# A change to a kernel

A Trainium2 kernel in raw Bass for eight cores. Each change is traced through the code before it is run; then its result is given, and at the end why.

## The inputs

The reference program's inputs, by name, type and shape, before any split over the cores:

~~~text
x: float32 [64, 128, 128]
ctx_1024: float32 [64, 120, 128]
_lenS2: int32 [64]
L0_attn_wq: float32 [128, 128]
L0_attn_wk: float32 [128, 128]
L0_attn_wv: float32 [128, 128]
L0_attn_out_w: float32 [128, 128]
L0_attn_out_b: float32 [128]
L0_xattn_W: float32 [128, 128]
L0_xattn_b: float32 [128]
L0_ffn_router_w: float32 [16, 128]
L0_ffn_bias: float32 [16]
L0_ffn_gate_w: float32 [16, 128, 128]
L0_ffn_up_w: float32 [16, 128, 128]
L0_ffn_down_w: float32 [16, 128, 128]
L0_ffn_sh_gate_w: float32 [128, 256]
L0_ffn_sh_up_w: float32 [128, 256]
L0_ffn_sh_down_w: float32 [256, 128]
~~~

## The kernel

This version passes the check below. Parts that the changes do not touch are left out, as marked.

~~~python
from contextlib import ExitStack
import concourse.bass as bass
from concourse import mybir
F32 = mybir.dt.float32
F32R = mybir.dt.float32r
BF16 = mybir.dt.bfloat16
I32 = mybir.dt.int32
ALU = mybir.AluOpType
ACT = mybir.ActivationFunctionType
AX = mybir.AxisListType
CORES = 8
BATCH, SEQ, DM = 64 // CORES, 128, 128
KEYS = 120
HEADS, HD = 16, 8
NB = 4
W = NB * SEQ
CHUNKS = BATCH // NB
QB = 2
QW = QB * SEQ
QUARTERS = BATCH // QB
QUARTER_UNITS = QB * 4
HU = 4
UB = HEADS // HU
UNITS = BATCH * UB
EXPERTS, GROUPS, PICKED_GROUPS, PICKED = 16, 4, 2, 4
EPG = EXPERTS // GROUPS
SHARED = 2
ALL_E = EXPERTS + SHARED
TILE = 128 // HU
VC = HD + 1
PAIRS = [(0, 0), (0, 1), (1, 0), (1, 1), (0, 2), (2, 0)]
PARTS = 3
MASK_ROWS = SEQ // 2
ROW_GROUPS = len(PAIRS) + 1
BIAS_GROUP = len(PAIRS)
ROWS = MASK_ROWS + ROW_GROUPS * HD
FILLS = 2
EPS = 1e-5
ROUTE_SCALE = 2.5
XSCALE = float(DM) ** -0.5
SENTINEL, TAKEN = -3e38, 3e38
NEG = -1.0e13
EXPERT_ORDER = [EXPERTS, *range(EXPERTS), EXPERTS + 1]
WARM = 15
BUFFERS = 3
BY_CHOICE = 4
FIRST_Q, FIRST_K = 384, 256
THIRDS = 3
PIECES = 3
def steps(table):
    return [(name, int(i)) for name, i in (step.split(".") for step in table.split())]
TENSOR_ORDER = steps("""
# ... lines 53 to 62 left out
VECTOR_ORDER = steps("""
# ... lines 64 to 70 left out
SCALAR_ORDER = steps("""
# ... lines 72 to 79 left out
POOL_ORDER = steps("""
# ... lines 81 to 87 left out
SECOND = [i >= ALL_E and i % 2 for i in range(CHUNKS * ALL_E)]
def count(name, order, step):
    return sum(done == name for done, _ in order[:order.index(step)])
class Signals:
    def __init__(self, nc, ctx):
        def sem(name):
            return ctx.enter_context(nc.semaphore(name))
# ... lines 95 to 108 left out
        self.s_ps, self.mx_ok, self.t_ps = sem("s_ps"), sem("mx_ok"), sem("t_ps")
        self.mt_ps, self.nm_hi, self.nm_ok, self.nm_in = sem("mt_ps"), sem("nm_hi"), sem("nm_ok"), [sem(f"nm_in{g}") for g in range(2)]
        self.p_ok, self.pv_ps = sem("p_ok"), sem("pv_ps")
# ... lines 112 to 119 left out
        self.r_ps, self.r_ok, self.comb_ok = sem("r_ps"), sem("r_ok"), sem("comb_ok")
        self.h_ps, self.u_ps, self.th_ok, self.a_ok = sem("h_ps"), sem("u_ps"), sem("th_ok"), sem("a_ok")
        self.g_ok, self.y_ps, self.ys_ok, self.acc_ok, self.out_ok = sem("g_ok"), sem("y_ps"), sem("ys_ok"), sem("acc_ok"), sem("out_ok")
        self.dve_step, self.len_ok, self.twice_ok, self.eps_ok, self.rs_ok, self.of_head_ok, self.mk_ok, self.last_ok = sem("dve_step"), sem("len_ok"), sem("twice_ok"), sem("eps_ok"), sem("rs_ok"), sem("of_head_ok"), sem("mk_ok"), sem("last_ok")
Q_COLS = ("ident", "wq", "wqs", "cosq", "sinq")
K_COLS = ("wk", "wks", "cosk", "sink", "wv")
LATE_COLS = ("wo", "wx", "rw", "kpos", "qpos", "before_g", "of_high")
WIDTH = {"rw": EXPERTS, "kpos": KEYS, "qpos": 1, "of_high": 1, "before_g": GROUPS * GROUPS}
def columns(tile, names):
    parts, at = [], 0
    for name in names:
        parts.append(tile[:, at:at + WIDTH.get(name, 128)])
        at += WIDTH.get(name, 128)
    return parts
def width(names):
    return sum(WIDTH.get(name, 128) for name in names)
def decoder(nc, x, ctxT, lens, q_side, k_side, late, rows, gate, up, down, mask_rows, bias_rows, out):
# ... lines 137 to 139 left out
    with ctx:
        def sb(name, shape, dt=F32):
            return ctx.enter_context(nc.sbuf_tensor(name, shape, dt))
        def ps(name):
            return ctx.enter_context(nc.psum_tensor(name, [128, W], F32))
# ... lines 145 to 152 left out
        with nc.sbuf_tensor("gate_raw", [DM, ALL_E, 128], F32) as gate_raw, nc.sbuf_tensor("up_raw", [DM, ALL_E, 128], F32) as up_raw:
            pass
        gate_l, up_l = sb("gate_l", [DM, ALL_E, 128], F32R), sb("up_l", [DM, ALL_E, 128], F32R)
        gate_h, up_h = sb("gate_h", [DM, ALL_E, 128], F32R), sb("up_h", [DM, ALL_E, 128], F32R)
        w_d = sb("w_d", [128, ALL_E, DM])
        mhalf, mone = sb("mhalf", [128, QB]), sb("mone", [128, 1])
        xl = sb("xl", [SEQ, BATCH, DM])
        xb = xl
        stats1, mv1 = sb("stats1", [128, 2, QB, 6]), sb("mv1", [128, 2, QB, 2])
        rstd1 = sb("rstd1", [128, 2, QB])
        xn1, xn1T = sb("xn1", [SEQ, NB, DM]), sb("xn1T", [DM, CHUNKS, W])
        rope_b = sb("rope_b", [128, QW])
        qr, kr = sb("qr", [128, W]), sb("kr", [128, W])
        split = sb("split", [128, 2, 2 * PARTS, QW], BF16)
        stack_sb = [sb(f"stacks{c}", [128, HEADS, 2, QW], BF16) for c in range(BUFFERS)]
        stacks = [stack_sb[h % BUFFERS] for h in range(QUARTERS)]
        Qs, Ks = [t[:, :, 0] for t in stacks], [t[:, :, 1] for t in stacks]
        mask_sb = sb("mask_sb", [MASK_ROWS, 2, SEQ], BF16)
        Vs = sb("Vs", [SEQ, CHUNKS, NB, HEADS, VC])
        mx = sb("mx", [128, 2, 2 * HEADS])
        high = sb("high", [2 * HEADS, 2, SEQ], BF16)
        nm = sb("nm", [128, 2, SEQ], BF16)
        of_head = sb("of_head", [128, HEADS], BF16)
        PT = sb("PT", [128, 2, W])
        ctxs = sb("ctxs", [DM, BATCH, KEYS])
        len_i, len_f = sb("len_i", [128, BATCH], I32), sb("len_f", [128, BATCH])
        kmask, qmask = sb("kmask", [128, BATCH, KEYS]), sb("qmask", [128, BATCH])
        VWs = sb("VWs", [KEYS, CHUNKS, W])
        Uc = sb("Uc", [128, W])
        rsum, at, atT = sb("rsum", [128, 2, HEADS]), sb("at", [SEQ, 2, DM]), sb("atT", [DM, 2, SEQ])
        x1, xw = sb("x1", [SEQ, BATCH, DM]), sb("xw", [SEQ, BATCH, DM])
        x2 = xw
        stats, mv, rstd = sb("stats", [128, 2, 6]), sb("mv", [128, 2, 2]), sb("rstd", [128, 2])
        xn2, xn2T = sb("xn2", [SEQ, 2, DM]), sb("xn2T", [DM, 2, SEQ])
        sm, sd, smax = sb("sm", [SEQ, 2, KEYS]), sb("sd", [SEQ, 2, KEYS]), sb("smax", [128, 2])
        P2, P2T = sb("P2", [SEQ, 2, KEYS]), sb("P2T", [KEYS, 2, SEQ])
        sum2, rsum2 = sb("sum2", [128, 2]), sb("rsum2", [128, 2])
        xn3 = x1
        x3T = xn1
        x3h, x3l = sb("x3h", [DM, CHUNKS, W], F32R), sb("x3l", [DM, CHUNKS, W], F32R)
        rth, rex = sb("rth", [128, NB, EXPERTS]), sb("rex", [128, NB, EXPERTS])
        score = sb("score", [128, NB, EXPERTS])
        choice, picked = sb("choice", [128, NB, EXPERTS + PICKED]), sb("picked", [128, NB, EXPERTS + PICKED])
        top = sb("top", [128, NB, 2 * PICKED])
        comb = sb("comb", [128, CHUNKS, NB, EXPERTS])
        top_a, top_b = sb("top_a", [128, NB, GROUPS, 2]), sb("top_b", [128, NB, GROUPS, 2])
        gsum, gsec, glow = (sb(n, [128, NB, GROUPS]) for n in ("gsum", "gsec", "glow"))
        grank, gsel, gfill = (sb(n, [128, NB, GROUPS]) for n in ("grank", "gsel", "gfill"))
        gcmp, geq = sb("gcmp", [128, NB, GROUPS, GROUPS]), sb("geq", [128, NB, GROUPS, GROUPS])
        tsum, trec = sb("tsum", [128, NB]), sb("trec", [128, NB])
        th = sb("th", [128, 2, W])
        gb = xn1T
        act_a = th
        yw = [t[:, :].rearrange("p (b d) -> p b d", b=NB) for t in (qr, kr)]
        pS, pT, pV, pX0, pX1, pH, pU, pY = (ps(n) for n in ("pS", "pT", "pV", "pX0", "pX1", "pH", "pU", "pY"))
        pX = (pX0, pX1)
        R_BANK = (pY,) * (CHUNKS - 1) + (pX[(BATCH - 1) % 2],)
        H_BANK, U_BANK, Y_BANK = (pH, pS), (pU, pT), (pY, pV)
        M_BANK = (pX1, pX1, pX1, pY) + (pV,) * (BATCH - 4)
        def third(i):
            return slice(i % THIRDS * ALL_E // THIRDS, (i % THIRDS + 1) * ALL_E // THIRDS)
        def before(e):
            same = [k for k in range(e) if SECOND[k] == SECOND[e]]
            return same[-1] if same else None
        s = Signals(nc, ctx)
        block = ctx.enter_context(nc.Block())
        STACKED = [16 * (len(PAIRS) + int(h < BUFFERS)) for h in range(QUARTERS)]
        def group_rows(g):
            first = MASK_ROWS + g
            return slice(first, first + ROW_GROUPS * (HD - 1) + 1, ROW_GROUPS)
        def half(h):
            return slice(h % 2 * QW, (h % 2 + 1) * QW)
        def pair(h):
            return slice(h % 2 * QB, (h % 2 + 1) * QB)
        def quarter(h):
            return slice(h * QB, (h + 1) * QB)
        def parts(h, k, p):
            return split[:, h % 2, PARTS + p if k else PARTS - 1 - p, :]
        def max_T(b):
            return M_BANK[b][0:2 * HEADS, 0:SEQ]
        def fill(engine_copy, h, k, part):
            heads = slice(part * HEADS // FILLS, (part + 1) * HEADS // FILLS)
            dst = stacks[h][0:MASK_ROWS, heads, k].rearrange("p h (b t) -> p h b t", b=QB)
            src = mask_sb[:, k, :].unsqueeze(1).unsqueeze(1).broadcast_to([MASK_ROWS, HEADS // FILLS, QB, SEQ])
            engine_copy(dst, src).then_inc(s.filled[h], 1)
        def fill_at(engine_copy, i):
            fill(engine_copy, i // (2 * FILLS), i // FILLS % 2, i % FILLS)
        @block.sync
        def _(sp):
            def bias(h):
                sp.dma_start(stacks[h][group_rows(BIAS_GROUP)], bias_rows).then_inc(s.stack_in[h], 16)
            def stack(h):
                if h >= BUFFERS:
                    sp.wait_ge(s.t_ps, (h - BUFFERS + 1) * QUARTER_UNITS)
                for (q, k), q_ok, k_ok in zip(PAIRS, (s.q0_ok, s.q0_ok, s.q1_ok, s.q1_ok, s.q0_ok, s.q2_ok), (s.k0_ok, s.k1_ok, s.k0_ok, s.k1_ok, s.k2_ok, s.k0_ok)):
                    sp.wait_ge(q_ok, h + 1)
                    sp.wait_ge(k_ok, h + 1)
                    two = split[:, h % 2, PARTS - 1 - q:PARTS + k + 1:k + q + 1, :]
                    sp.dma_start(stacks[h][group_rows(PAIRS.index((q, k)))], two).then_inc(s.stack_in[h], 16)
            def load(h):
                sp.dma_start(xl[:, quarter(h), :], x_c[h]).then_inc(s.x_in[h], 16)
            load(0)
            sp.dma_start(mask_sb[:, :, :], mask_rows).then_inc(s.mask_in, 16)
            load(1)
            sp.dma_start(q_sb[:, FIRST_Q:], q_side[:, FIRST_Q:]).then_inc(s.qb_in, 16)
            sp.dma_start(k_sb[:, FIRST_K:], k_side[:, FIRST_K:]).then_inc(s.kb_in, 16)
            bias(0)
            load(2)
            load(3)
            sp.dma_start(len_i[:, :], lens.unsqueeze(0).broadcast_to([128, BATCH])).then_inc(s.c_in, 16)
            sp.dma_start(ctxs[:, :, :], ctxT.rearrange("b d k -> d b k")).then_inc(s.c_in, 16)
            sp.dma_start(late_sb[:, :], late).then_inc(s.late_in, 16)
            stack(0)
            bias(1)
            sp.dma_start(rows_sb[:, :], rows.unsqueeze(0).broadcast_to([128, rows.shape[0]])).then_inc(s.rows_in, 16)
            stack(1)
            bias(2)
            sp.dma_start(gate_raw[:, :, :], gate).then_inc(s.gate_in, 16)
            stack(2)
            sp.dma_start(up_raw[:, :, :], up).then_inc(s.up_in, 16)
            stack(3)
            sp.dma_start(w_d[:, :, :], down).then_inc(s.down_in, 16)
            sp.wait_ge(s.acc_ok, 2 * ALL_E)
            sp.dma_start(out_c[0], x2[:, 0:NB, :]).then_inc(s.out_ok, 16)
            sp.wait_ge(s.last_ok, 1)
            sp.dma_start(out_c[1][:, 0:QB], x2[:, NB:NB + QB, :]).then_inc(s.out_ok, 16)
            sp.wait_ge(s.out_ok, 16 * (CHUNKS + 1))
        @block.gpsimd
        def _(pool):
# ... lines 282 to 284 left out
            sums = [0]
            def rstd_of(dst, var, signal, added=False):
                if not added:
                    sums[0] += 1
                    pool.tensor_scalar(var, var, EPS, None, ALU.add).then_inc(s.eps_ok, 1)
                    pool.wait_ge(s.eps_ok, sums[0])
                pool.tensor_tensor(dst, var, mhalf[:, 0:var.shape[1]], ALU.pow).then_inc(signal, 1)
            for step, i in POOL_ORDER:
# ... lines 293 to 305 left out
                if step == "XK":
                    pool.wait_ge(s.qa_in, 16)
                    pool.wait_ge(s.cleared, 7)
                    pool.tensor_tensor(of_head[0:2 * HEADS, :], idf[0:2 * HEADS, 0:HEADS], idf[0:2 * HEADS, HEADS:2 * HEADS], ALU.add).then_inc(s.of_head_ok, 1)
                if step == "A3":
                    pool.wait_ge(s.q0_ok, h + 1)
# ... lines 312 to 315 left out
                if step == "XB":
                    if h == 0:
                        pool.wait_ge(s.rows_in, 16)
                    pool.wait_ge(s.xn1_ok, h + 1)
                    pool.tensor_tensor(xb[:, quarter(h)], xl[:, quarter(h)], bo_b.unsqueeze(1).broadcast_to([128, QB, DM]), ALU.add).then_inc(s.xb_ok, 1)
                if step == "MK":
                    if i == 0:
# ... lines 323 to 325 left out
                        pool.wait_ge(s.len_ok, 1)
                        pool.tensor_scalar(qmask[:, :], len_f[:, :], qpos, NEG, ALU.is_le, ALU.mult).then_inc(s.len_ok, 1)
                        pool.wait_ge(s.len_ok, 2)
                    pool.tensor_scalar(kmask[:, i, :], kpos, len_f[:, i:i + 1], qmask[:, i:i + 1], ALU.is_ge, ALU.mult).then_inc(s.mk_ok, 1)
                if step == "M":
                    pool.wait_ge(s.mx_ok, (i + 1) * UB)
                    if i >= 2:
                        pool.wait_ge(s.mt_ps, i - 1)
                    pool.tensor_copy(mx[:, g, HEADS:], mx[:, g, 0:HEADS]).then_inc(s.twice_ok, 1)
                if step == "W":
# ... lines 336 to 339 left out
                    pool.wait_ge(s.high_ok, w + 1)
                    pool.tensor_tensor(lo[:, piece, :], raw[:, piece, :], hi[:, piece, :].bitcast(F32), ALU.subtract).then_inc(s.low_ok, 1)
                if step == "N2":
                    pool.wait_ge(s.var2_ok, i + 1)
                    rstd_of(rstd[:, g:g + 1], mv[:, g, 1:2], s.rstd2_ok)
                if step == "XW":
                    if i == 0:
                        pool.wait_ge(s.rows_in, 16)
                    pool.wait_ge(s.x1_ok, i + 1)
                    pool.tensor_tensor(xw[:, i, :], x1[:, i, :], bx_b, ALU.add).then_inc(s.xw_ok, 1)
                if step == "C6":
                    pool.wait_ge(s.p2_ok, i + 1)
# ... lines 352 to 355 left out
                if step == "F":
# ... lines 357 to 363 left out
                    so_far = x2[:, m * NB + p * QB:m * NB + (p + 1) * QB, :]
                    pool.tensor_tensor(so_far, yw[e % 2][:, p * QB:(p + 1) * QB], so_far, ALU.add).then_inc(s.acc_ok, 1)
        @block.scalar
        def _(act):
            def copy(dst, src, signal):
                act.activation(dst, src, ACT.Copy).then_inc(signal, 1)
            act.dma_start(q_sb[:, 0:FIRST_Q], q_side[:, 0:FIRST_Q]).then_inc(s.qa_in, 16)
            act.dma_start(k_sb[:, 0:FIRST_K], k_side[:, 0:FIRST_K]).then_inc(s.ka_in, 16)
            for step, i in SCALAR_ORDER:
# ... lines 373 to 398 left out
                if step == "VW":
                    act.wait_ge(s.vw_ps, c + 1)
                    copy(VWs[:, c], pX0[0:KEYS, :], s.vw_ok)
                if step == "M":
                    act.wait_ge(s.mt_ps, i + 1)
                    act.activation(high[:, g, :], max_T(i), ACT.Copy, scale=-1.0).then_inc(s.nm_hi, 1)
                if step == "MD":
                    act.wait_ge(s.nm_ok, i + 1)
                    h, seq = i // QB, slice(g * SEQ, (g + 1) * SEQ)
                    first = MASK_ROWS + (HD - 2) * ROW_GROUPS + BIAS_GROUP
                    act.dma_start(Qs[h][first:first + ROW_GROUPS + 1:ROW_GROUPS, :, seq], nm[0:2 * HEADS, g, :]).then_inc(s.nm_in[g], 16)
                if step == "T":
                    act.wait_ge(s.t_ps, i + 1)
                    if i >= 2:
                        act.wait_ge(s.pv_ps, i - 1)
                    act.activation(PT[:, i % 2, :], pT[:, :], ACT.Exp).then_inc(s.p_ok, 1)
                if step == "U":
                    act.wait_ge(s.pv_ps, (i + 1) * UB)
                    if i > 0:
                        act.wait_ge(s.c1_ps, i)
                    copy(Uc[:, :], pV[:, :], s.uc_ok)
                if step == "C2":
                    act.wait_ge(s.c2_ps, i + 1)
                    copy(atT[:, g], pX[g][:, 0:SEQ], s.atT_ok)
                if step == "C4":
                    act.wait_ge(s.c4_ps, i + 1)
                    copy(xn2T[:, g], pX[g][:, 0:SEQ], s.xn2T_ok)
                if step == "P2":
                    act.wait_ge(s.sd_ok, i + 1)
                    act.activation(P2[:, g], sm[:, g], ACT.Exp, bias=smax[:, g:g + 1], scale=-1.0, accum_out=sum2[:, g:g + 1]).then_inc(s.p2_ok, 1)
                if step == "C6":
                    act.wait_ge(s.c6_ps, i + 1)
                    copy(P2T[:, g], pX[g][0:KEYS, 0:SEQ], s.p2T_ok)
                if step == "W":
                    raw_in, raw, hi = ((s.gate_in, gate_raw, gate_h), (s.up_in, up_raw, up_h))[i // THIRDS]
                    if i % THIRDS == 0:
                        act.wait_ge(raw_in, 16)
                    copy(hi[:, third(i), :], raw[:, third(i), :], s.high_ok)
                if step == "L3":
                    bank = R_BANK[c]
                    act.wait_ge(s.x3_ps, c + 1)
                    copy(x3h[:, c], bank[:, :], s.x3T_ok)
                    copy(x3T[:, :, :].rearrange("p b t -> p (b t)"), bank[:, :], s.x3T_ok)
                if step == "R":
                    act.wait_ge(s.r_ps, c + 1)
                    logits = R_BANK[c][:, 0:NB * EXPERTS].rearrange("p (b e) -> p b e", b=NB)
                    act.activation(rth[:, :, :], logits, ACT.Tanh, scale=0.5).then_inc(s.r_ok, 1)
                    act.activation(rex[:, :, :], logits, ACT.Exp, scale=-1.0).then_inc(s.r_ok, 1)
                if step == "E":
                    act.wait_ge(s.h_ps, i + 1)
                    if i >= 2:
                        act.wait_ge(s.g_ok, i - 1)
                    act.activation(th[:, i % 2, :], H_BANK[SECOND[i]][:, :], ACT.Tanh, scale=0.5).then_inc(s.th_ok, 1)
                if step == "F":
                    m, place = divmod(i, ALL_E)
                    e, bank = EXPERT_ORDER[place], Y_BANK[SECOND[i]]
                    act.wait_ge(s.y_ps, i + 1)
                    if i == 0:
                        act.wait_ge(s.q2_ok, QUARTERS)
                        act.wait_ge(s.k2_ok, QUARTERS)
                    if i >= 2:
                        act.wait_ge(s.acc_ok, 2 * (i - 1))
                    if place == 1:
                        act.wait_ge(s.comb_ok, m + 1)
                    if e < EXPERTS:
                        for q in range(NB):
                            last = act.activation(yw[i % 2][:, q, :], bank[:, q * SEQ:(q + 1) * SEQ], ACT.Copy, scale=comb[:, m, q, e:e + 1])
                    else:
                        last = act.activation((qr, kr)[i % 2][:, :], bank[:, :], ACT.Copy)
                    last.then_inc(s.ys_ok, 1)
            act.wait_ge(s.last_ok, 2)
            act.dma_start(out_c[1][:, QB:NB], x2[:, NB + QB:2 * NB, :]).then_inc(s.out_ok, 16)
        @block.vector
        def _(dve):
            steps = [0]
            def link(ins):
                steps[0] += 1
                ins.then_inc(s.dve_step, 1)
                dve.wait_ge(s.dve_step, steps[0])
            def moments(src, st, mean_var, signal, add=False):
                rows_n = src.shape[1]
                for q in range(rows_n):
                    last = dve.bn_stats(st[:, q, :], src[:, q, :])
                link(last)
                for q in range(rows_n):
                    last = dve.bn_aggr(mean_var[:, q, :], st[:, q, :])
                if add:
                    link(last)
                    last = dve.tensor_scalar(mean_var[:, :, 1], mean_var[:, :, 1], EPS, None, ALU.add)
                last.then_inc(signal, 1)
            def normalise(dst, src, mean_var, dev, signal):
                for q in range(src.shape[1]):
                    last = dve.tensor_scalar(dst[:, q, :], src[:, q, :], mean_var[:, q, 0:1], dev[:, q:q + 1], ALU.subtract, ALU.mult)
                last.then_inc(signal, 1)
            def by_batch(tile):
                return tile.unsqueeze(1).broadcast_to([128, QB, SEQ])
            for step, i in VECTOR_ORDER:
                c, g, h = i, i % 2, i
                one = slice(g, g + 1)
                if step == "FL":
                    dve.wait_ge(s.mask_in, 16)
                    fill_at(dve.tensor_copy, i)
                if step == "A0":
                    dve.wait_ge(s.x_in[h], 16)
                    if h >= 2:
                        dve.wait_ge(s.xn1_ok, h - 1)
                    moments(xl[:, quarter(h)], stats1[:, g], mv1[:, g], s.var1_ok, add=h == 0)
                if step == "N1":
                    dve.wait_ge(s.rstd1_ok, h + 1)
# ... lines 508 to 510 left out
                if step in ("AQ", "AK"):
# ... lines 512 to 520 left out
                    for name, done in (("AQ", s.rq_ok), ("AK", s.rk_ok)):
                        if count(name, VECTOR_ORDER, (step, i)):
                            dve.wait_ge(done, count(name, VECTOR_ORDER, (step, i)))
                    link(dve.tensor_tensor(three[1], three[3], by_batch(sin), ALU.mult))
                    dve.tensor_tensor(r[:, half(h)], r[:, half(h)], rope_b[:, :], ALU.add).then_inc((s.rq_ok, s.rk_ok)[k], 1)
                if step == "A3":
                    dve.wait_ge(s.k0_ok, h + 1)
# ... lines 528 to 532 left out
                if step == "S":
                    b, u = divmod(i, UB)
                    dve.wait_ge(s.s_ps, i + 1)
                    if u == 0 and b >= 2:
                        dve.wait_ge(s.mt_ps, b - 1)
                    dve.reduce_max(mx[:, b % 2, u * HU:(u + 1) * HU], pS[:, :].rearrange("p (j k) -> p j k", j=HU), AX.X).then_inc(s.mx_ok, 1)
                if step == "M":
                    dve.wait_ge(s.nm_hi, i + 1)
# ... lines 541 to 544 left out
                    elif i >= 2:
                        dve.wait_ge(s.t_ps, (i - 1) * UB)
                    dve.scalar_tensor_tensor(nm[0:2 * HEADS, g, :], high[:, g, :], of_high, max_T(i), ALU.mult, ALU.subtract).then_inc(s.nm_ok, 1)
                if step == "C1":
                    dve.wait_ge(s.c1_ps, i + 1)
                    heads = pX[g][:, :].rearrange("p (h d) -> p h d", d=TILE)
                    link(dve.reciprocal(rsum[:, g, :], heads[:, :, HD]))
                    dve.tensor_tensor(at[:, g].rearrange("p (h d) -> p h d", d=HD), heads[:, :, 0:HD],
                                      rsum[:, g, :].unsqueeze(2).broadcast_to([128, HEADS, HD]), ALU.mult).then_inc(s.at_ok, 1)
                if step == "C3":
                    dve.wait_ge(s.c3_ps, i + 1)
                    dve.wait_ge(s.xb_ok, i // QB + 1)
                    dve.tensor_tensor(x1[:, i, :], pX[g][:, 0:DM], xb[:, i, :], ALU.add).then_inc(s.x1_ok, 1)
                    if i >= 2:
                        dve.wait_ge(s.xn3_ok, i - 1)
# ... lines 560 to 567 left out
                if step == "C5":
                    dve.wait_ge(s.c5_ps, i + 1)
                    dve.wait_ge(s.mk_ok, i + 1)
                    dve.tensor_tensor_reduce(sm[:, g], pX[g][:, 0:KEYS], kmask[:, i, :], -XSCALE, TAKEN, ALU.add, ALU.min, smax[:, one]).then_inc(s.sd_ok, 1)
                if step == "C7":
                    dve.wait_ge(s.c7_ps, i + 1)
                    dve.wait_ge(s.xw_ok, i + 1)
                    dve.wait_ge(s.rs_ok, i + 1)
                    dve.scalar_tensor_tensor(x2[:, i, :], pX[g][:, 0:DM], rsum2[:, one], xw[:, i, :], ALU.mult, ALU.add).then_inc(s.x2_ok, 1)
                    dve.wait_ge(s.x2_ok, i + 1)
                    moments(x2[:, i:i + 1, :], stats[:, one], mv[:, one], s.var3_ok)
                if step == "L3":
                    dve.wait_ge(s.x3T_ok, 2 * c + 2)
                    dve.tensor_tensor(x3l[:, c], x3T[:, :, :].rearrange("p b t -> p (b t)"), x3h[:, c].bitcast(F32), ALU.subtract).then_inc(s.x3_ok, 1)
                if step[0] == "K":
                    chosen = choice[:, :, 0:EXPERTS]
                if step == "K0":
                    dve.wait_ge(s.r_ok, 2 * c + 2)
                    if c == 0:
                        dve.wait_ge(s.cleared, 5)
                    dve.tensor_scalar(rth[:, :, :], rth[:, :, :], 0.5, 0.5, ALU.mult, ALU.add)
                    link(dve.tensor_scalar(rex[:, :, :], rex[:, :, :], 1.0, None, ALU.add))
                    dve.reciprocal(score[:, :, :], rex[:, :, :])
                    link(dve.tensor_tensor(chosen, rth[:, :, :], rb_b.unsqueeze(1).broadcast_to([128, NB, EXPERTS]), ALU.add))
                if step == "K1":
                    pairs = chosen.rearrange("p b (g t u) -> p b g t u", g=GROUPS, u=2)
# ... lines 594 to 598 left out
                    link(dve.tensor_tensor(gsec[:, :, :], gsec[:, :, :], glow[:, :, :], ALU.max))
                    link(dve.tensor_tensor(gsum[:, :, :], gsum[:, :, :], gsec[:, :, :], ALU.add))
                if step == "K2":
                    shape = [128, NB, GROUPS, GROUPS]
                    mine, other = gsum[:, :, :].unsqueeze(3).broadcast_to(shape), gsum[:, :, :].unsqueeze(2).broadcast_to(shape)
                    earlier = bef_g.rearrange("p (a b) -> p a b", a=GROUPS).unsqueeze(1).broadcast_to(shape)
                    dve.tensor_tensor(gcmp[:, :, :, :], other, mine, ALU.is_gt)
                    link(dve.tensor_tensor(geq[:, :, :, :], other, mine, ALU.is_equal))
                    link(dve.tensor_tensor(geq[:, :, :, :], geq[:, :, :, :], earlier, ALU.mult))
                    link(dve.tensor_tensor(gcmp[:, :, :, :], gcmp[:, :, :, :], geq[:, :, :, :], ALU.add))
                    link(dve.reduce_sum(grank[:, :, :], gcmp[:, :, :, :], AX.X))
                    dve.tensor_scalar(gsel[:, :, :], grank[:, :, :], float(PICKED_GROUPS), None, ALU.is_lt)
                    link(dve.tensor_scalar(gfill[:, :, :], grank[:, :, :], float(PICKED_GROUPS), -1.0, ALU.is_ge, ALU.mult))
                    members = chosen.rearrange("p b (g u) -> p b g u", g=GROUPS)
                    for of_group, op in ((gsel, ALU.mult), (gfill, ALU.add)):
                        link(dve.tensor_tensor(members, members, of_group[:, :, :].unsqueeze(3).broadcast_to([128, NB, GROUPS, EPG]), op))
                if step == "K3":
                    for q in range(NB):
                        last = dve.max(top[:, q, :], choice[:, q, 0:EXPERTS])
                    link(last)
                    link(dve.memset(top[:, :, PICKED:], SENTINEL))
                    for q in range(NB):
                        last = dve.match_replace(picked[:, q, :], top[:, q, :], choice[:, q, :], TAKEN)
                    link(last)
                    link(dve.scalar_tensor_tensor(score[:, :, :], picked[:, :, 0:EXPERTS], TAKEN, score[:, :, :], ALU.is_equal, ALU.mult))
                    link(dve.reduce_sum(tsum[:, :], score[:, :, :], AX.X))
                    link(dve.tensor_scalar(tsum[:, :], tsum[:, :], 1e-20, None, ALU.add))
                    link(dve.reciprocal(trec[:, :], tsum[:, :]))
                    dve.scalar_tensor_tensor(comb[:, c], score[:, :, :], ROUTE_SCALE, trec[:, :].unsqueeze(2).broadcast_to([128, NB, EXPERTS]),
                                             ALU.mult, ALU.mult).then_inc(s.comb_ok, 1)
                if step == "E":
                    dve.wait_ge(s.th_ok, i + 1)
                    dve.scalar_tensor_tensor(act_a[:, i % 2, :], th[:, i % 2, :], 1.0, H_BANK[SECOND[i]][:, :], ALU.add, ALU.mult).then_inc(s.a_ok, 1)
                    dve.wait_ge(s.a_ok, i + 1)
                    dve.wait_ge(s.u_ps, i + 1)
                    if i >= 2:
                        dve.wait_ge(s.y_ps, i - 1)
                    dve.scalar_tensor_tensor(gb[:, i % 2, :], act_a[:, i % 2, :], 0.5, U_BANK[SECOND[i]][:, :], ALU.mult, ALU.mult).then_inc(s.g_ok, 1)
                if step == "F":
                    dve.wait_ge(s.y_ps, i + 1)
                    for p in range(2):
                        dve.wait_ge(s.acc_ok, 2 * (i - 1) + p + 1)
                        half_of = x2[:, i // ALL_E * NB + p * QB:i // ALL_E * NB + (p + 1) * QB, :]
                        y = Y_BANK[SECOND[i]][:, p * QW:(p + 1) * QW].rearrange("p (b d) -> p b d", b=QB)
                        dve.tensor_tensor(half_of, y, half_of, ALU.add).then_inc(s.last_ok, 1)
        @block.tensor
        def _(pe):
            def transpose(dst, src):
                return pe.transpose(dst, src, idf)
            pe.wait_ge(s.cleared, 1)
            def warm(bank, n, cols):
                for _ in range(n):
                    pe.matmul(bank[:, 0:cols].rearrange("p (j k) -> p j k", k=128), ones_r[:, :], ones_r[:, :].unsqueeze(1).broadcast_to([128, cols // 128, 128]),
                              start=True, stop=True)
            warm(pV, WARM, W)
            roped = False
            for nth, (step, i) in enumerate(TENSOR_ORDER):
                if step == "KW":
                    if TENSOR_ORDER.index(("V", 0)) > nth:
                        warm(pV, i, QW)
                    else:
                        if not roped:
                            pe.wait_ge(s.rq_ok, QUARTERS)
                            roped = True
                        warm(pU, i, QW)
                    continue
                c, g = i, i % 2
                b, u = i // UB, i % UB
                seq, h = slice(b % QB * SEQ, (b % QB + 1) * SEQ), i
                if step == "A1":
                    if h == 0:
                        pe.wait_ge(s.qa_in, 16)
                    else:
                        pe.wait_ge(s.xT_ok, h)
                    if h >= 2:
# ... lines 674 to 678 left out
                if step in ("AQ", "AK"):
                    plain, swapped, bank, done = ((w_q, w_qs, pU, s.q_ps), (w_k, w_ks, pY, s.k_ps))[int(step == "AK")]
                    if step == "AQ":
                        pe.wait_ge(s.xT_ok, h + 1)
                    else:
                        pe.wait_ge(s.xT_ok, h + 1)
                        pe.wait_ge(s.ka_in, 16)
                    if h > 0:
                        pe.wait_ge((s.rq_ok, s.rk_ok)[int(step == "AK")], h)
                    pe.matmul(bank[:, 0:QW], plain, xn1T[:, h // 2, half(h)], start=True, stop=True)
                    pe.matmul(bank[:, QW:2 * QW], swapped, xn1T[:, h // 2, half(h)], start=True, stop=True).then_inc(done, 1)
                if step == "AV":
                    pe.wait_ge(s.xT_ok, min(h + 2, QUARTERS))
# ... lines 692 to 695 left out
                    for q in range(QB):
                        last = pe.matmul(pH[:, q * SEQ:(q + 1) * SEQ], xn1T[:, h // 2, h % 2 * QW + q * SEQ:h % 2 * QW + (q + 1) * SEQ], w_v, start=True, stop=True)
                    last.then_inc(s.v_ps, 1)
                if step == "VW":
# ... lines 700 to 707 left out
                if step == "S":
# ... lines 709 to 712 left out
                    if i > 0:
                        pe.wait_ge(s.mx_ok, i)
                    for j in range(HU):
                        h = u * HU + j
# ... lines 717 to 727 left out
                if step == "T":
# ... lines 729 to 734 left out
                    if i > 0:
                        pe.wait_ge(s.p_ok, i)
                    for j in range(HU):
                        h = u * HU + j
# ... lines 739 to 743 left out
                if step == "V":
                    pe.wait_ge(s.p_ok, i + 1)
                    if i % QUARTER_UNITS == 0:
                        pe.wait_ge(s.v_ok, i // QUARTER_UNITS + 1)
# ... lines 748 to 751 left out
                    for j in range(HU):
                        last = pe.matmul(pV[j * TILE:j * TILE + VC, u * SEQ:(u + 1) * SEQ], Vs[:, b // NB, b % NB, u * HU + j, :],
                                         PT[:, i % 2, j * SEQ:(j + 1) * SEQ], start=True, stop=True)
                    last.then_inc(s.pv_ps, 1)
                if step == "C1":
                    pe.wait_ge(s.uc_ok, i + 1)
                    if i == 0:
                        pe.wait_ge(s.vw_ok, CHUNKS)
                    if i == 1:
                        pe.wait_ge(s.nm_ok, 3)
# ... lines 762 to 769 left out
                if step == "C3":
                    pe.wait_ge(s.atT_ok, i + 1)
                    pe.matmul(pX[g][:, 0:DM], atT[:, g], w_o, start=True, stop=True).then_inc(s.c3_ps, 1)
                if step == "C4":
                    pe.wait_ge(s.xn2_ok, i + 1)
                    transpose(pX[g][:, 0:SEQ], xn2[:, g]).then_inc(s.c4_ps, 1)
                if step == "C5":
                    pe.wait_ge(s.xn2T_ok, i + 1)
                    pe.matmul(pX[g][:, 0:KEYS], xn2T[:, g], ctxs[:, i, :], start=True, stop=True).then_inc(s.c5_ps, 1)
                if step == "C6":
                    pe.wait_ge(s.p2_ok, i + 1)
                    transpose(pX[g][0:KEYS, 0:SEQ], P2[:, g]).then_inc(s.c6_ps, 1)
                if step == "C7":
                    pe.wait_ge(s.p2T_ok, i + 1)
                    pe.matmul(pX[g][:, 0:DM], P2T[:, g], VWs[:, i // NB, i % NB * DM:(i % NB + 1) * DM], start=True, stop=True).then_inc(s.c7_ps, 1)
                if step in ("L3", "R"):
                    bank = R_BANK[c]
                if step == "L3":
                    pe.wait_ge(s.xn3_ok, (c + 1) * NB)
                    if c == 0:
                        pe.wait_ge(s.nm_ok, 4)
                        pe.wait_ge(s.xT_ok, QUARTERS)
                    for q in range(NB):
                        last = transpose(bank[:, q * SEQ:(q + 1) * SEQ], xn3[:, c * NB + q, :])
                    last.then_inc(s.x3_ps, 1)
                if step == "R":
                    pe.wait_ge(s.x3T_ok, 2 * c + 2)
                    for q in range(NB):
                        last = pe.matmul(bank[:, q * EXPERTS:(q + 1) * EXPERTS], x3T[:, q, :], w_r, start=True, stop=True)
                    last.then_inc(s.r_ps, 1)
                if step in ("E", "F"):
                    m, place = divmod(i, ALL_E)
                    e, past = EXPERT_ORDER[place], before(i)
                if step == "E":
                    if i == 0:
                        pe.wait_ge(s.low_ok, 2 * THIRDS * PIECES)
                        pe.wait_ge(s.v_ok, QUARTERS)
                        pe.wait_ge(s.rq_ok, QUARTERS)
                        pe.wait_ge(s.rk_ok, QUARTERS)
                    if place == 0:
                        pe.wait_ge(s.x3_ok, m + 1)
                    for banks, hi, lo, free, done, over in ((H_BANK, gate_h, gate_l, s.a_ok, s.h_ps, s.mx_ok), (U_BANK, up_h, up_l, s.g_ok, s.u_ps, s.p_ok)):
                        bank = banks[SECOND[i]][:, :]
                        if past is not None:
                            pe.wait_ge(free, past + 1)
                        elif SECOND[i]:
                            pe.wait_ge(over, UNITS)
                        pe.matmul(bank, lo[:, e, :], x3h[:, m], start=True, stop=False)
                        pe.matmul(bank, hi[:, e, :], x3l[:, m], start=False, stop=False)
                        pe.matmul(bank, hi[:, e, :], x3h[:, m], start=False, stop=True).then_inc(done, 1)
                if step == "F":
                    if i == 0:
                        pe.wait_ge(s.down_in, 16)
                        pe.wait_ge(s.r_ok, 2)
                    pe.wait_ge(s.g_ok, i + 1)
                    if past is not None:
                        pe.wait_ge(s.ys_ok, past + 1)
                    elif SECOND[i]:
                        pe.wait_ge(s.uc_ok, BATCH)
                    for q in range(NB):
                        last = pe.matmul(Y_BANK[SECOND[i]][:, q * SEQ:(q + 1) * SEQ], gb[:, i % 2, q * SEQ:(q + 1) * SEQ], w_d[:, e, :], start=True, stop=True)
                    last.then_inc(s.y_ps, 1)
BY_DIM = [h * HD + d for d in range(HD) for h in range(HEADS)]
def constants():
    import numpy as np
    bf = mybir.dt.np(BF16)
    f = np.float32
    pos = np.arange(SEQ, dtype=f)
    half = DM // 2
    freqs = (f(1.0) / np.power(f(10000.0), np.arange(half, dtype=f) / f(half), dtype=f)).astype(f)
    ang = (pos[:, None] * freqs[None, :]).astype(f)
    cos, sin = np.cos(ang).T, np.sin(ang).T
    cos, sin = np.concatenate([cos, cos])[BY_DIM], np.concatenate([-sin, sin])[BY_DIM]
    scale = f(1.0 / np.sqrt(HD))
    slopes = np.array([2.0 ** (-8.0 * (i + 1) / HEADS) for i in range(HEADS)], f)
    def parts(a):
        got = []
        for _ in range(PARTS):
            got.append(a.astype(bf))
            a = a - got[-1].astype(f)
        return np.stack(got)
    bias = parts(np.tile(slopes[:, None] * pos[None, :], (1, QB)))
    ones = np.ones_like(bias)
    half_bias = np.stack([np.concatenate([ones, -bias, np.zeros_like(bias[:2])]), np.concatenate([bias, ones, ones[:2]])], 2)
    first = 2 * np.arange(SEQ // 2, dtype=f)[:, None]
    mask_q = np.where(pos == first, f(2.0 ** 40), np.where(pos == first + 1, f(2.0 ** -43), f(0.0)))
    mask_k = np.where(pos == first, f(-2.0 ** -83), np.where(pos == first + 1, f(-1.0), np.where(pos > first, f(-2.0 ** 83), f(0.0))))
    ident = np.eye(128, dtype=f)
    return {
        "cosq": (cos * scale).astype(f), "sinq": (sin * scale).astype(f), "cosk": cos.astype(f), "sink": sin.astype(f),
        "ident": ident,
        "mask_rows": np.stack([mask_q, mask_k], 1).astype(bf), "bias_rows": half_bias,
        "kpos": np.tile(np.arange(KEYS, dtype=f), (128, 1)), "qpos": pos[:, None].copy(),
        "of_high": np.repeat(np.array([0.0, -1.0, 0.0, 0.0], f), [HEADS, HEADS, HEADS, DM - 3 * HEADS])[:, None],
        "before_g": np.tile(np.tril(np.ones((GROUPS, GROUPS), f), -1).reshape(1, -1), (128, 1)),
    }
def kernel(**inputs):
# ... lines 867 to 871 left out
    def swapped(w):
        return np.concatenate([w[half:], w[:half]])[BY_DIM].T
    def by_row(routed, shared):
        return np.concatenate([routed.transpose(1, 0, 2), shared], 1)
    def split_shared(w):
        return w.reshape(DM, SHARED, DM)
    cols = constants()
    cols |= {
        "wq": a["L0_attn_wq"][BY_DIM].T, "wqs": swapped(a["L0_attn_wq"]), "wk": a["L0_attn_wk"][BY_DIM].T, "wks": swapped(a["L0_attn_wk"]),
        "wv": a["L0_attn_wv"].T, "wo": a["L0_attn_out_w"].T, "wx": a["L0_xattn_W"].T, "rw": a["L0_ffn_router_w"].T,
    }
    whole = {
        "q_side": np.concatenate([cols[n] for n in Q_COLS], 1), "k_side": np.concatenate([cols[n] for n in K_COLS], 1),
        "late": np.concatenate([cols[n] for n in LATE_COLS], 1),
        "rows": np.concatenate([a["L0_attn_out_b"], a["L0_xattn_b"], a["L0_ffn_bias"]]),
        "gate": by_row(a["L0_ffn_gate_w"], split_shared(a["L0_ffn_sh_gate_w"])), "up": by_row(a["L0_ffn_up_w"], split_shared(a["L0_ffn_sh_up_w"])),
# ... lines 888 to 894 left out
        for core in range(CORES)
    ]
    nc = bacc.Bacc("TRN2", target_bir_lowering=False, num_devices=1)
    args = [nc.dram_tensor(k, v.shape, mybir.dt.from_np(v.dtype), kind="ExternalInput").ap() for k, v in per_core[0].items()]
    args.append(nc.dram_tensor("out_dram", (BATCH, SEQ, DM), F32, kind="ExternalOutput").ap())
# ... lines 900 to 903 left out
~~~

## The check

Each version is built for the chip and then run in the instruction-level simulator with its race detector on. The run must end, and the outputs must be finite and agree with the reference within bounds. A version can fail by a data race, a semaphore race, a deadlock, NaN or inf, wrong values, a read of memory that it has not written, or a refusal by the build. The simulator fills memory that was never written with NaN and refuses most reads of bytes that still belong to an earlier tile.

## Change 1, to the kernel above

~~~diff
--- before.py
+++ after.py
@@ -211,6 +211,9 @@
         M_BANK = (pX1, pX1, pX1, pY) + (pV,) * (BATCH - 4)
         def third(i):
             return slice(i % THIRDS * ALL_E // THIRDS, (i % THIRDS + 1) * ALL_E // THIRDS)
+        def columns_of(i):
+            n = 2 if i == CHUNKS * ALL_E - 1 else 1
+            return [(i + 1 + p, slice(p * W // n, (p + 1) * W // n)) for p in range(n)]
         def before(e):
             same = [k for k in range(e) if SECOND[k] == SECOND[e]]
             return same[-1] if same else None
@@ -445,10 +448,11 @@
                     act.activation(rth[:, :, :], logits, ACT.Tanh, scale=0.5).then_inc(s.r_ok, 1)
                     act.activation(rex[:, :, :], logits, ACT.Exp, scale=-1.0).then_inc(s.r_ok, 1)
                 if step == "E":
-                    act.wait_ge(s.h_ps, i + 1)
                     if i >= 2:
                         act.wait_ge(s.g_ok, i - 1)
-                    act.activation(th[:, i % 2, :], H_BANK[SECOND[i]][:, :], ACT.Tanh, scale=0.5).then_inc(s.th_ok, 1)
+                    for nth, cols in columns_of(i):
+                        act.wait_ge(s.h_ps, nth)
+                        act.activation(th[:, i % 2, cols], H_BANK[SECOND[i]][:, cols], ACT.Tanh, scale=0.5).then_inc(s.th_ok, 1)
                 if step == "F":
                     m, place = divmod(i, ALL_E)
                     e, bank = EXPERT_ORDER[place], Y_BANK[SECOND[i]]
@@ -627,16 +631,17 @@
                     dve.scalar_tensor_tensor(comb[:, c], score[:, :, :], ROUTE_SCALE, trec[:, :].unsqueeze(2).broadcast_to([128, NB, EXPERTS]),
                                              ALU.mult, ALU.mult).then_inc(s.comb_ok, 1)
                 if step == "E":
-                    dve.wait_ge(s.th_ok, i + 1)
-                    dve.scalar_tensor_tensor(act_a[:, i % 2, :], th[:, i % 2, :], 1.0, H_BANK[SECOND[i]][:, :], ALU.add, ALU.mult).then_inc(s.a_ok, 1)
-                    dve.wait_ge(s.a_ok, i + 1)
-                    dve.wait_ge(s.u_ps, i + 1)
-                    if i >= 2:
-                        dve.wait_ge(s.y_ps, i - 1)
-                    dve.scalar_tensor_tensor(gb[:, i % 2, :], act_a[:, i % 2, :], 0.5, U_BANK[SECOND[i]][:, :], ALU.mult, ALU.mult).then_inc(s.g_ok, 1)
+                    for nth, cols in columns_of(i):
+                        dve.wait_ge(s.th_ok, nth)
+                        dve.scalar_tensor_tensor(act_a[:, i % 2, cols], th[:, i % 2, cols], 1.0, H_BANK[SECOND[i]][:, cols], ALU.add, ALU.mult).then_inc(s.a_ok, 1)
+                        dve.wait_ge(s.a_ok, nth)
+                        dve.wait_ge(s.u_ps, nth)
+                        if i >= 2:
+                            dve.wait_ge(s.y_ps, i - 1)
+                        dve.scalar_tensor_tensor(gb[:, i % 2, cols], act_a[:, i % 2, cols], 0.5, U_BANK[SECOND[i]][:, cols], ALU.mult, ALU.mult).then_inc(s.g_ok, 1)
                 if step == "F":
-                    dve.wait_ge(s.y_ps, i + 1)
                     for p in range(2):
+                        dve.wait_ge(s.y_ps, i + 1 + p)
                         dve.wait_ge(s.acc_ok, 2 * (i - 1) + p + 1)
                         half_of = x2[:, i // ALL_E * NB + p * QB:i // ALL_E * NB + (p + 1) * QB, :]
                         y = Y_BANK[SECOND[i]][:, p * QW:(p + 1) * QW].rearrange("p (b d) -> p b d", b=QB)
@@ -808,27 +813,29 @@
                         pe.wait_ge(s.rk_ok, QUARTERS)
                     if place == 0:
                         pe.wait_ge(s.x3_ok, m + 1)
-                    for banks, hi, lo, free, done, over in ((H_BANK, gate_h, gate_l, s.a_ok, s.h_ps, s.mx_ok), (U_BANK, up_h, up_l, s.g_ok, s.u_ps, s.p_ok)):
-                        bank = banks[SECOND[i]][:, :]
-                        if past is not None:
-                            pe.wait_ge(free, past + 1)
-                        elif SECOND[i]:
-                            pe.wait_ge(over, UNITS)
-                        pe.matmul(bank, lo[:, e, :], x3h[:, m], start=True, stop=False)
-                        pe.matmul(bank, hi[:, e, :], x3l[:, m], start=False, stop=False)
-                        pe.matmul(bank, hi[:, e, :], x3h[:, m], start=False, stop=True).then_inc(done, 1)
+                    for nth, cols in columns_of(i):
+                        for banks, hi, lo, free, done, over in ((H_BANK, gate_h, gate_l, s.a_ok, s.h_ps, s.mx_ok), (U_BANK, up_h, up_l, s.g_ok, s.u_ps, s.p_ok)):
+                            bank = banks[SECOND[i]][:, cols]
+                            if past is not None:
+                                pe.wait_ge(free, past + 1)
+                            elif SECOND[i]:
+                                pe.wait_ge(over, UNITS)
+                            pe.matmul(bank, lo[:, e, :], x3h[:, m, cols], start=True, stop=False)
+                            pe.matmul(bank, hi[:, e, :], x3l[:, m, cols], start=False, stop=False)
+                            pe.matmul(bank, hi[:, e, :], x3h[:, m, cols], start=False, stop=True).then_inc(done, 1)
                 if step == "F":
                     if i == 0:
                         pe.wait_ge(s.down_in, 16)
                         pe.wait_ge(s.r_ok, 2)
-                    pe.wait_ge(s.g_ok, i + 1)
                     if past is not None:
                         pe.wait_ge(s.ys_ok, past + 1)
                     elif SECOND[i]:
                         pe.wait_ge(s.uc_ok, BATCH)
-                    for q in range(NB):
-                        last = pe.matmul(Y_BANK[SECOND[i]][:, q * SEQ:(q + 1) * SEQ], gb[:, i % 2, q * SEQ:(q + 1) * SEQ], w_d[:, e, :], start=True, stop=True)
-                    last.then_inc(s.y_ps, 1)
+                    for nth, cols in columns_of(i):
+                        pe.wait_ge(s.g_ok, nth)
+                        for q in range(cols.start // SEQ, cols.stop // SEQ):
+                            last = pe.matmul(Y_BANK[SECOND[i]][:, q * SEQ:(q + 1) * SEQ], gb[:, i % 2, q * SEQ:(q + 1) * SEQ], w_d[:, e, :], start=True, stop=True)
+                        last.then_inc(s.y_ps, 1)
 BY_DIM = [h * HD + d for d in range(HD) for h in range(HEADS)]
 def constants():
     import numpy as np
~~~

### Trace

1. The diff by hunk.
 - `columns_of(i)`: one `(i + 1, slice(0, 512))` for i < 35; for i = 35 `(36, slice(0, 256))` and `(37, slice(256, 512))`.
 - ACT "E": the `h_ps` wait moves behind `g_ok`; tanh runs per column slice, with one `th_ok` each.
 - DVE "E": the two products run per slice; waits on `th_ok`, `a_ok`, `u_ps` use `nth`.
 - DVE "F": the `y_ps` wait moves into the half loop as `i + 1 + p`.
 - PE "E": the six gate and up matmuls run per slice, into `H_BANK` and `U_BANK` slices.
 - PE "F": `g_ok` is waited per slice; the `Y_BANK` matmuls are split 2 + 2, with one `y_ps` each.

2. Slices and banks. CHUNKS = 64/8/4 = 2 and ALL_E = 18, so the last index is 35. W = 512, giving 256 columns or 1024 bytes of fp32 per half. `SECOND[35]` is true (35 >= 18 and odd), so H, U and Y are `pS`, `pT` and `pV`. Each is declared `[128, W]` in F32, exactly one 2 KiB bank per partition. Both halves of one tensor therefore lie in the same bank and in all four quadrants.

3. Unsplit trips. For i = 0, `nth` = 1, and every wait has its former value. For i = 18, `nth` = 19, also as before. On ACT the order of two waits swaps; both must be met before the tanh, so its gating stays the same. These trips close.

4. Counts at i = 35. `h_ps`, `u_ps`, `th_ok`, `a_ok`, `g_ok` and `y_ps` each reach 35 through i = 34 and then 36 and 37. Each has one producing engine. Could 37 be met early by another increment? No: only the second slice supplies it. In PE "F" the slice starts divided by 128 give q = 0, 1 and then 2, 3, with `last` set in each.

5. Deadlock at i = 35? PE "E" waits for `a_ok` and `g_ok` at `past + 1` = 34, with past = 33; these belong to earlier work. ACT half 0 needs `h_ps` 36, DVE half 0 needs `th_ok` 36 and `u_ps` 36, and PE "F" half 0 needs `g_ok` 36. Half 1 repeats this with 37. PE "E" issues both halves without needing any result of half 0, so no cycle appears in the printed lines. The order tables are left out, but their entries do not change.

6. SBUF. Does DVE half 0 meet ACT half 1 in `th`? DVE touches columns 0:256 of `th[:, 1]`, with `act_a = th`; ACT writes 256:512. They are disjoint, and DVE half 1 waits for `th_ok` 37. `gb[:, 1, 0:256]` is read by PE while DVE writes 256:512, again disjoint. Reuse of the slots is held by `g_ok` 34 on ACT and `y_ps` 34 on DVE. SBUF closes.

7. Accumulation. The second slice's `start=True` on `pS` clears the written-bits of the whole bank. Does this spoil half 0? Its third matmul has `stop=True` and was issued earlier on PE. The Trainium skill's PSUM page says that a first matmul clears bits, not data; the TensorE page says matmuls complete in program order. No later matmul adds to columns 0:256, so the sums stay right. The same holds for `pT`. Each `pV` matmul is a complete group of its own.

8. Legality of operands. The moving operands shrink to 256 columns of `x3h` and `x3l`, and each output stays inside one bank. The two DVE products each take one input from PSUM and one from SBUF. Source and destination shapes agree at [128, 256]. None of this gives the build a reason to refuse.

9. Bank sharing in "E". The PE stream for i = 35 is three matmuls to `pS[:, 0:256]` (`h_ps` to 36), three to `pT[:, 0:256]` (`u_ps` to 36), then three to `pS[:, 256:512]`. ACT may start `H_BANK[SECOND[i]][:, cols]` at `h_ps` 36. What keeps PE's write to the second half of `pS` behind that read? The only PE wait is `pe.wait_ge(free, past + 1)`, that is `a_ok` >= 34, which was already met for the first slice. It asks nothing about `th_ok` 36 or `a_ok` 36. So the PE write and the ACT read are unordered in the same bank and quadrants; the following DVE read of `pS[:, 0:256]` is unordered too.

10. In time, only three 256-column matmuls to `pT` lie between the signal and the new `pS` writes. The ACT read and the dependent DVE read need longer than that by the engine pages' fixed costs, so overlap is likely. Before the edit, all three matmuls wrote the full bank and `h_ps` followed, so the readers began after the last PE write to it.

11. `pT`: DVE reads columns 0:256 after `u_ps` 36. PE's second `pT` group waits for `g_ok` 34 only, so it is unordered with that read as well, even if it may finish first in practice. ACT half 1 reading `pS[:, 256:512]` is also unordered with DVE half 0 reading `pS[:, 0:256]`: `th_ok` 36 starts DVE, and `h_ps` 37 starts ACT.

12. `pV` in "F": PE writes columns 256:512 once `g_ok` is 37. DVE reads columns 0:256 once `y_ps` is 36 and `acc_ok` is 69. No wait orders these either; formerly `y_ps` 36 followed all four matmuls.

13. Does disjointness of columns excuse this? The PSUM page says that two engines on one bank and quadrant at once collide even at disjoint columns, that the hardware does not arbitrate, and that guarding belongs per bank and quadrant. So the column split closes only the byte overlap.

14. Weighing. Counts, SBUF, accumulation and deadlock all close. Unordered same-bank accesses remain in `pS`, `pT` and `pV`; the first met is PE writing `pS[:, 256:512]` against ACT reading `pS[:, 0:256]` at the last expert. The forecast is a PSUM bank conflict reported as a data race. What remains uncertain is whether the simulator's detector judges by bank or only by bytes; by bytes alone the version would pass with right values.

Verdict before the run: it fails with a data race (chance of passing: 30 in 100).

### Result

The version failed with a data race.

~~~text
PsumBankConflict: PSUM bank conflict (core 0): Activation READ(pS) and the earlier PE WRITE(pS) both use PSUM bank 0, partitions 0-31, and nothing orders them: the earlier instruction is PE instruction #1021 and engine Activation is only synchronized with PE instructions through #1015.
Prior Instruction I-3398 :  PE Matmult out=[dt.float32@pS_set+256:[[512, 128], [1, 256]]] in=[dt.float32r@x3h_set+768:[[1024, 128], [1, 256]], dt.float32r@gate_h_set+2176:[[2304, 128], [1, 128]]] start_tensor_calc=False stop_tensor_calc=True tile_size=(128, 128) tile_position=(0, 0)  update:S[h_ps]++1
Current Instruction I-1180 : ACT Activation wait:S[h_ps]>=36 out=[dt.float32@th_set+512:[[1024, 128], [1, 256]]] in=[dt.float32@pS_set:[[512, 128], [1, 256]], 0, 0.5, 0] func=ActivationFunctionType.Tanh  update:S[th_ok]++1
~~~

## Trying a fix

Step 9 found it: I-3398 finishes a group in `pS` columns 256:512, PE #1021, while I-1180 reads columns 0:256 after `h_ps` 36, synchronized through #1015. Steps 11 and 12 name the same slip in `pT` and `pV`. The second half needs its own banks.

~~~diff
--- before.py
+++ after.py
@@ -86,5 +86,5 @@
     F.66 F.67 F.68 F.69
 """)
-SECOND = [i >= ALL_E and i % 2 for i in range(CHUNKS * ALL_E)]
+SECOND = [i >= ALL_E and i % 2 for i in range(CHUNKS * ALL_E)] + [2]
 def count(name, order, step):
     return sum(done == name for done, _ in order[:order.index(step)])
@@ -208,5 +208,5 @@
         pX = (pX0, pX1)
         R_BANK = (pY,) * (CHUNKS - 1) + (pX[(BATCH - 1) % 2],)
-        H_BANK, U_BANK, Y_BANK = (pH, pS), (pU, pT), (pY, pV)
+        H_BANK, U_BANK, Y_BANK = (pH, pS, pX1), (pU, pT, pX0), (pY, pV, pY)
         M_BANK = (pX1, pX1, pX1, pY) + (pV,) * (BATCH - 4)
         def third(i):
@@ -453,5 +453,5 @@
                     for nth, cols in columns_of(i):
                         act.wait_ge(s.h_ps, nth)
-                        act.activation(th[:, i % 2, cols], H_BANK[SECOND[i]][:, cols], ACT.Tanh, scale=0.5).then_inc(s.th_ok, 1)
+                        act.activation(th[:, i % 2, cols], H_BANK[SECOND[nth - 1]][:, cols], ACT.Tanh, scale=0.5).then_inc(s.th_ok, 1)
                 if step == "F":
                     m, place = divmod(i, ALL_E)
@@ -634,10 +634,10 @@
                     for nth, cols in columns_of(i):
                         dve.wait_ge(s.th_ok, nth)
-                        dve.scalar_tensor_tensor(act_a[:, i % 2, cols], th[:, i % 2, cols], 1.0, H_BANK[SECOND[i]][:, cols], ALU.add, ALU.mult).then_inc(s.a_ok, 1)
+                        dve.scalar_tensor_tensor(act_a[:, i % 2, cols], th[:, i % 2, cols], 1.0, H_BANK[SECOND[nth - 1]][:, cols], ALU.add, ALU.mult).then_inc(s.a_ok, 1)
                         dve.wait_ge(s.a_ok, nth)
                         dve.wait_ge(s.u_ps, nth)
                         if i >= 2:
                             dve.wait_ge(s.y_ps, i - 1)
-                        dve.scalar_tensor_tensor(gb[:, i % 2, cols], act_a[:, i % 2, cols], 0.5, U_BANK[SECOND[i]][:, cols], ALU.mult, ALU.mult).then_inc(s.g_ok, 1)
+                        dve.scalar_tensor_tensor(gb[:, i % 2, cols], act_a[:, i % 2, cols], 0.5, U_BANK[SECOND[nth - 1]][:, cols], ALU.mult, ALU.mult).then_inc(s.g_ok, 1)
                 if step == "F":
                     for p in range(2):
@@ -645,5 +645,5 @@
                         dve.wait_ge(s.acc_ok, 2 * (i - 1) + p + 1)
                         half_of = x2[:, i // ALL_E * NB + p * QB:i // ALL_E * NB + (p + 1) * QB, :]
-                        y = Y_BANK[SECOND[i]][:, p * QW:(p + 1) * QW].rearrange("p (b d) -> p b d", b=QB)
+                        y = Y_BANK[SECOND[i + p]][:, p * QW:(p + 1) * QW].rearrange("p (b d) -> p b d", b=QB)
                         dve.tensor_tensor(half_of, y, half_of, ALU.add).then_inc(s.last_ok, 1)
         @block.tensor
@@ -815,6 +815,8 @@
                         pe.wait_ge(s.x3_ok, m + 1)
                     for nth, cols in columns_of(i):
+                        if nth > i + 1:
+                            pe.wait_ge(s.r_ok, 2 * CHUNKS)
                         for banks, hi, lo, free, done, over in ((H_BANK, gate_h, gate_l, s.a_ok, s.h_ps, s.mx_ok), (U_BANK, up_h, up_l, s.g_ok, s.u_ps, s.p_ok)):
-                            bank = banks[SECOND[i]][:, cols]
+                            bank = banks[SECOND[nth - 1]][:, cols]
                             if past is not None:
                                 pe.wait_ge(free, past + 1)
@@ -834,6 +836,8 @@
                     for nth, cols in columns_of(i):
                         pe.wait_ge(s.g_ok, nth)
+                        if nth > i + 1:
+                            pe.wait_ge(s.ys_ok, i)
                         for q in range(cols.start // SEQ, cols.stop // SEQ):
-                            last = pe.matmul(Y_BANK[SECOND[i]][:, q * SEQ:(q + 1) * SEQ], gb[:, i % 2, q * SEQ:(q + 1) * SEQ], w_d[:, e, :], start=True, stop=True)
+                            last = pe.matmul(Y_BANK[SECOND[nth - 1]][:, q * SEQ:(q + 1) * SEQ], gb[:, i % 2, q * SEQ:(q + 1) * SEQ], w_d[:, e, :], start=True, stop=True)
                         last.then_inc(s.y_ps, 1)
 BY_DIM = [h * HD + d for d in range(HD) for h in range(HEADS)]
~~~

Only the second half of expert 35 selects index 2. `pX1` is free after `r_ok` 4, `pX0` after the chain to `x3_ok` 2, and `pY` after `ys_ok` 35. All three waits concern earlier work, so no cycle appears. No semaphore total or PSUM size changes. The remaining risk is a late use of `pX0`, `pX1` or `pY` in the left-out lines and order tables; the printed steps make that unlikely. Chance of passing: 88 in 100.

The patched version passed the check.

The run confirms the patched version in the simulator; it was not run on a chip. The patch cures the fault: the halves use `pS` and `pX1`, `pT` and `pX0`, `pV` and `pY`, and the split stays. It gives up some freedom: the second half's product now waits for `ys_ok` 35. The forecast's "expert 35" is step index 35; the expert is 17. That `pX0`, `pX1` and `pY` are free rests partly on left-out lines and order tables. No run tested a hunk alone.

## Why change 1 failed

The rule that decides the case is on the PSUM page: accesses by two engines to one bank and quadrant must be ordered, even at disjoint columns. Before change 1, `h_ps` 36 followed PE's last write to the bank for that step, so the signal covered every write. A run on the chip could go wrong: by the PSUM page an overlap raises `PSUM_COLLISION`, and colliding reads mostly return wrong data.

The trace in hindsight. The forecast was right, by the right cause. Step 9 decided it, and steps 7 and 13 hold as well.

Step 10's "overlap is likely" is an estimate, which no run measured.

The result settles step 14's doubt: the checker judges by bank, since the reported columns are disjoint.

Steps 11 and 12 named further unordered pairs in `pT`, `pS` and `pV`; the message does not report them. The patched version has none of them, since the two halves of the last step share no gate, up or product bank. Step 5 rested partly on the omitted order tables.

To carry over. When a matmul and its readers are split into column slices with a signal per slice, check whether the next slice writes the same PSUM bank in the same quadrants: the earlier slice's signal no longer covers that write, and disjoint columns do not order it.
